# Split-precision (float32r) bias product, final chunk drained in three pieces, and a reorganised TensorE product schedule

A Trainium2 kernel in raw Bass, reviewed for correctness before it was run.

## The reference

~~~python
import numpy as np
import jax
import jax.numpy as jnp
def _softmax(x, axis=-1):
    return jax.nn.softmax(x, axis=axis)
def _gelu(x):
    return jax.nn.gelu(x, approximate=True)
def _silu(x):
    return jax.nn.silu(x)
def _sigmoid(x):
    return jax.nn.sigmoid(x)
def _layernorm(x, axis=-1, eps=1e-05):
    m = jnp.mean(x, axis=axis, keepdims=True)
    v = jnp.var(x, axis=axis, keepdims=True)
    return (x - m) / jnp.sqrt(v + eps)
def _scatter_add(tgt, idx, src, axis=0):
    return tgt.at[idx].add(src)
def _segment_sum(src, seg, n):
    return jax.ops.segment_sum(src, seg, n)
kernel_name = 'mk_cond_resid_d1_seqx_r2_babfcd'
def setup_inputs(seed: int=0):
    np.random.seed(seed)
    _w = jnp.asarray
    def _rec_inputs():
        import jax
        import jax.numpy as jnp
        _rk = jax.random.key(seed)
        x = 4.136e-05 + 0.9999 * jax.random.normal(jax.random.fold_in(_rk, 1), (128, 128, 512), jnp.float32)
        _lenS = 128 - jax.random.randint(jax.random.fold_in(_rk, 7), (128,), 0, max(1, 128 // 4) + 1, jnp.int32)
        _lenS2 = 128 - jax.random.randint(jax.random.fold_in(_rk, 8), (128,), 0, max(1, 128 // 4) + 1, jnp.int32)
        cond_1024 = -0.00499425 + 1.0058 * jax.random.normal(jax.random.fold_in(_rk, 11), (128, 512), jnp.float32)
        return (x, cond_1024)
    x, cond_1024 = _rec_inputs()
    def _L0_cond_setup():
        import jax, jax.numpy as jnp
        import numpy as np
        B, N, D, C = (32, 128, 512, 512)
        key = jax.random.key(seed)
        k1, k2, k3, k4 = jax.random.split(key, 4)
        scale = 1.0 / np.sqrt(D)
        return {'encoded_utterance': jax.random.normal(k1, (B, D), dtype=jnp.float32), 'element_embeddings': jax.random.normal(k2, (B, N, D), dtype=jnp.float32), 'weight_matrix': jax.random.normal(k3, (2 * D, C), dtype=jnp.float32) * scale, 'W_proj': jax.random.normal(k4, (D, D), dtype=jnp.float32) * scale, 'b_proj': jnp.zeros((D,), dtype=jnp.float32)}
    _L0_cond_all = _L0_cond_setup()
    _L0_cond_in = {k: v for k, v in _L0_cond_all.items() if k in ('weight_matrix', 'W_proj', 'b_proj')}
    del _L0_cond_all
    return {'x': x, 'cond_1024': cond_1024, 'L0_cond_weight_matrix': _L0_cond_in['weight_matrix'], 'L0_cond_W_proj': _L0_cond_in['W_proj'], 'L0_cond_b_proj': _L0_cond_in['b_proj']}
def reference(x, cond_1024, L0_cond_weight_matrix, L0_cond_W_proj, L0_cond_b_proj):
    import jax
    import jax.numpy as jnp
    def _L0_cond_ref(encoded_utterance, element_embeddings, weight_matrix, W_proj, b_proj):
        import jax, jax.numpy as jnp
        import numpy as np
        B, N, D, C = (32, 128, 512, 512)
        u = jax.nn.gelu(encoded_utterance @ W_proj + b_proj, approximate=False)
        W_u, W_e = (weight_matrix[:D], weight_matrix[D:])
        logits = (u @ W_u)[:, None, :] + jnp.einsum('bnd,dc->bnc', element_embeddings, W_e)
        return logits
    x = x + _L0_cond_ref(cond_1024, x, L0_cond_weight_matrix, L0_cond_W_proj, L0_cond_b_proj)
    return x
_drawn_inputs = setup_inputs
def setup_inputs(seed=0):
    import zlib
    import numpy as np
    out = dict(_drawn_inputs(seed))
    spreads = {'L0_cond_b_proj': (0.0, 0.1)}
    factors = {}
    for name, (base, spread) in spreads.items():
        noise = np.random.default_rng([zlib.crc32(name.encode()), seed]).standard_normal(out[name].shape)
        drawn = base * np.exp(spread * noise) if base else spread * noise
        out[name] = jnp.asarray(drawn.astype(out[name].dtype))
    for name, factor in factors.items():
        out[name] = (out[name] * factor).astype(out[name].dtype)
    return out
~~~

## The kernel before

This version passed the check below.

~~~python
from contextlib import ExitStack
import concourse.bass as bass
from concourse import mybir
F32 = mybir.dt.float32
F32R = mybir.dt.float32r
BF16 = mybir.dt.bfloat16
ALU = mybir.AluOpType
ACT = mybir.ActivationFunctionType
P = 128
Q = 32
NQ = P // Q
TILES_PER_CHUNK = 2
CHUNKS_PER_GROUP = 4
N_RAW = 2
N_SPLIT = 4
N_BANKS = 4
N_STORE = 4
LEAD = 4
DIRECT = 2
WARM_UP = (5, 0, 1)
def build_cond_residual(nc, x, cond, weight_matrix, w_proj, b_proj, out):
    B, N, D = x.shape
    C = weight_matrix.shape[1]
    assert B == P and D == C == 4 * P
    NJ = D // P
    NM = B // Q
    T = TILES_PER_CHUNK
    G = CHUNKS_PER_GROUP * T
    TILE = NM * P
    CHUNKS = N // T
    PER_TURN = N_RAW * CHUNKS_PER_GROUP
    TURNS = CHUNKS // PER_TURN
    assert T == 2 and PER_TURN % N_SPLIT == 0 and PER_TURN == 2 * N_STORE and N_BANKS == N_SPLIT
    assert DIRECT == 2 and N_BANKS >= DIRECT + 2
    w_u_dram = weight_matrix[0:D, :].rearrange("(p j) c -> p j c", j=NJ)
    w_e_dram = weight_matrix[D:2 * D, :].rearrange("(p j) c -> p j c", j=NJ)
    w_proj_dram = w_proj.rearrange("(p j) c -> p j c", j=NJ)
    b_proj_dram = b_proj.rearrange("(p j) -> p j", j=NJ)
    x_dram = x.rearrange("(i m) n (q w) -> q i m n w", m=NM, q=NQ)
    with ExitStack() as ctx:
        def sb(name, shape, dt=F32):
            return ctx.enter_context(nc.sbuf_tensor(name, shape, dt))
        def sem(name):
            return ctx.enter_context(nc.semaphore(name))
        x_raw = [sb(f"x_raw{s}", [P, G * TILE]) for s in range(N_RAW)]
        x_t = [sb(f"x_t{s}", [P, T, NJ, B]) for s in range(N_SPLIT)]
        x_hi = [sb(f"x_hi{s}", [P, T, NJ, B], F32R) for s in range(N_SPLIT)]
        x_lo = [sb(f"x_lo{s}", [P, T, NJ, B], F32R) for s in range(N_SPLIT)]
        y = [sb(f"y{s}", [P, 2 * T, C]) for s in range(N_STORE)]
        w_e = sb("w_e", [P, NJ, C])
        w_hi = sb("w_hi", [P, NJ, C], F32R)
        w_lo = sb("w_lo", [P, NJ, C], F32R)
        w_proj_sb = sb("w_proj_sb", [P, NJ, C])
        w_u = sb("w_u", [P, NJ, C])
        b_proj_sb = sb("b_proj_sb", [P, NJ])
        cond_sb = sb("cond_sb", [B, D])
        cond_t = sb("cond_t", [P, NJ, B])
        u_t = sb("u_t", [P, NJ, B])
        bias = sb("bias", [P, C])
        ident = sb("ident", [P, P])
        zeros = sb("zeros", [P, C], BF16)
        scratch = sb("scratch", [P, 1])
        banks = [ctx.enter_context(nc.psum_tensor(f"banks{s}", [P, T, C], F32)) for s in range(N_BANKS)]
        direct_psum = [banks[DIRECT][:, t, :].rearrange("p (j b) -> p j b", j=NJ) for t in range(T)]
        cond_psum = banks[N_BANKS - 1][:, 1, :].rearrange("p (j b) -> p j b", j=NJ)
        h_psum = banks[N_BANKS - 1][:, 0, :].rearrange("p (e b) -> p e b", e=NJ)
        bias_psum = banks[N_BANKS - 1][:, 1, :]
        cond_loaded = sem("cond_loaded")
        w_proj_loaded = sem("w_proj_loaded")
        b_proj_loaded = sem("b_proj_loaded")
        w_e_loaded = [sem(f"w_e_loaded{j}") for j in range(NJ)]
        w_u_loaded = sem("w_u_loaded")
        direct_loaded = [sem(f"direct_loaded{n}") for n in range(3)]
        first_blocks_loaded = [sem(f"first_blocks_loaded{n}") for n in range(2)]
        x_loaded = [sem(f"x_loaded{s}") for s in range(N_RAW)]
        zeros_ready = sem("zeros_ready")
        scratch_written = sem("scratch_written")
        ident_zeroed = sem("ident_zeroed")
        ident_ready = sem("ident_ready")
        cond_flipped = sem("cond_flipped")
        cond_ready = sem("cond_ready")
        h_ready = sem("h_ready")
        u_ready = sem("u_ready")
        bias_summed = sem("bias_summed")
        bias_ready = sem("bias_ready")
        w_diag_ready = sem("w_diag_ready")
        w_hi_ready = [sem(f"w_hi_ready{j}") for j in range(NJ)]
        w_lo_ready = [sem(f"w_lo_ready{j}") for j in range(NJ)]
        direct_flipped = sem("direct_flipped")
        direct_hi_ready = sem("direct_hi_ready")
        direct_lo_ready = sem("direct_lo_ready")
        turned = sem("turned")
        hi_ready = sem("hi_ready")
        lo_ready = sem("lo_ready")
        multiplied = sem("multiplied")
        last_multiplied = sem("last_multiplied")
        evacuated = sem("evacuated")
        last_evacuated = sem("last_evacuated")
        stored = [sem(f"stored{s}") for s in range(N_STORE)]
        last_stored = sem("last_stored")
        block = ctx.enter_context(nc.Block())
        LOADS = NQ * 16
        def raw_block(slot, tile, count):
            return x_raw[slot][:, tile * TILE:(tile + count) * TILE].rearrange(
                "p (m n w) -> p m n w", m=NM, n=count)
        direct = x_raw[0][:, 0:DIRECT * T * TILE].rearrange("p (n d) -> p n d", n=DIRECT * T)
        @block.sync
        def _(sp):
            def load_x(slot, n, tile, count, loaded):
                for q in range(NQ):
                    sp.dma_start(raw_block(slot, tile, count)[Q * q:Q * (q + 1)],
                                 x_dram[q, :, :, bass.ds(n, count), :]).then_inc(loaded, 16)
            def store(slot, n):
                sp.dma_start(out[:, bass.ds(n, 2 * T), :], y[slot][:, :, :]).then_inc(stored[slot], 16)
            def load_direct(n, tile, count):
                sp.dma_start(direct[:, tile:tile + count, :], x[:, tile:tile + count, :]).then_inc(direct_loaded[n], 16)
            def load_w_e(j):
                sp.dma_start(w_e[:, j, :], w_e_dram[:, j, :]).then_inc(w_e_loaded[j], 16)
            load_direct(0, 0, 1)
            load_direct(1, 1, 1)
            for j in range(NJ):
                load_w_e(j)
            load_direct(2, T, T)
            sp.dma_start(cond_sb[:, :], cond).then_inc(cond_loaded, 16)
            sp.dma_start(w_proj_sb[:, :, :], w_proj_dram).then_inc(w_proj_loaded, 16)
            sp.dma_start(b_proj_sb[:, :], b_proj_dram).then_inc(b_proj_loaded, 16)
            load_x(0, DIRECT * T, DIRECT * T, T, first_blocks_loaded[0])
            sp.dma_start(w_u[:, :, :], w_u_dram).then_inc(w_u_loaded, 16)
            load_x(0, (DIRECT + 1) * T, (DIRECT + 1) * T, T, first_blocks_loaded[1])
            load_x(1, G, 0, G, x_loaded[1])
            def turn(it, first, last):
                for s in range(N_RAW):
                    chunk = it * PER_TURN + s * CHUNKS_PER_GROUP
                    if not last:
                        sp.wait_ge(turned, chunk + CHUNKS_PER_GROUP - DIRECT)
                        if first and s == 0:
                            sp.wait_ge(direct_flipped, DIRECT * T)
                        load_x(s, (chunk + PER_TURN) * T, 0, G, x_loaded[s])
                    if not (first and s == 0):
                        sp.wait_ge(evacuated, chunk)
                        store((2 * s - 1) % N_STORE, (chunk - 2) * T)
                    sp.wait_ge(evacuated, chunk + 2)
                    store(2 * s, chunk * T)
            turn(0, True, False)
            with sp.Fori(1, TURNS - 1) as it:
                turn(it, False, False)
            turn(TURNS - 1, False, True)
            sp.wait_ge(evacuated, CHUNKS - 1)
            sp.dma_start(out[:, N - 2 * T:N - T, :], y[N_STORE - 1][:, 0:T, :]).then_inc(last_stored, 16)
            for t in range(T):
                sp.wait_ge(last_evacuated, t + 1)
                sp.dma_start(out[:, N - T + t, :], y[N_STORE - 1][:, T + t, :]).then_inc(last_stored, 16)
            for s in range(N_STORE - 1):
                sp.wait_ge(stored[s], 16 * TURNS)
            sp.wait_ge(stored[N_STORE - 1], 16 * (TURNS - 1))
            sp.wait_ge(last_stored, 16 * (T + 1))
        @block.gpsimd
        def _(pool):
            pool.memset(ident[:, :], 0.0).then_inc(ident_zeroed, 1)
            pool.wait_ge(ident_zeroed, 1)
            pool.affine_select(out=ident[:, :], in_=ident[:, :], compare_op=ALU.not_equal, fill=1.0,
                               base=0, pattern=[[-1, P]], channel_multiplier=1).then_inc(ident_ready, 1)
            pool.wait_ge(ident_ready, 1)
            for j in range(NJ):
                pool.wait_ge(w_e_loaded[j], 16)
                diag = w_e[:, j, :].rearrange("p (a r) -> p a r", r=NJ)[:, :, j]
                pool.tensor_tensor(diag, diag, ident[:, :], ALU.add).then_inc(w_diag_ready, 1)
            def lo(chunk, s, first):
                pool.wait_ge(hi_ready, chunk + 1 - DIRECT)
                if not first:
                    pool.wait_ge(multiplied, chunk - N_SPLIT + 1)
                pool.tensor_tensor(x_lo[s][:, :, :, :], x_t[s][:, :, :, :], x_hi[s][:, :, :, :].bitcast(F32),
                                   ALU.subtract).then_inc(lo_ready, 1)
            for c in range(DIRECT, N_SPLIT):
                lo(c, c, True)
            with pool.Fori(1, CHUNKS // N_SPLIT) as it:
                for s in range(N_SPLIT):
                    lo(it * N_SPLIT + s, s, False)
        @block.scalar
        def _(act):
            def direct_hi(n):
                act.wait_ge(direct_flipped, n + 1)
                act.copy(x_hi[n // T][:, n % T, :, :], direct_psum[n % T]).then_inc(direct_hi_ready, 1)
            act.wait_ge(zeros_ready, 1)
            act.copy(scratch[:, :], zeros[:, 0:1]).then_inc(scratch_written, 1)
            for n in range(T):
                direct_hi(n)
            for j in range(1, NJ):
                act.wait_ge(w_diag_ready, j + 1)
                act.copy(w_hi[:, j, :], w_e[:, j, :]).then_inc(w_hi_ready[j], 1)
            for n in range(T, DIRECT * T):
                direct_hi(n)
            def hi(chunk, s, first):
                act.wait_ge(turned, chunk + 1 - DIRECT)
                if not first:
                    act.wait_ge(multiplied, chunk - N_SPLIT + 1)
                act.copy(x_hi[s][:, :, :, :], x_t[s][:, :, :, :]).then_inc(hi_ready, 1)
            hi(2, 2, True)
            act.wait_ge(h_ready, 1)
            act.wait_ge(b_proj_loaded, 16)
            for e in range(NJ):
                last = act.activation(u_t[:, e, :], h_psum[:, e, :], ACT.Gelu, bias=b_proj_sb[:, e:e + 1])
            last.then_inc(u_ready, 1)
            for c in range(3, N_SPLIT):
                hi(c, c, True)
            with act.Fori(1, CHUNKS // N_SPLIT) as it:
                for s in range(N_SPLIT):
                    hi(it * N_SPLIT + s, s, False)
        @block.vector
        def _(dve):
            def transpose(out_, in_):
                return dve.transpose(out_.rearrange("p j (i m) -> p m j i", m=NM),
                                     in_.rearrange("p m (k j) -> p m j k", k=Q))
            def transpose_chunk(chunk, c, raw, first):
                if not first:
                    dve.wait_ge(lo_ready, chunk - N_SPLIT + 1 - DIRECT)
                for t in range(T):
                    last = transpose(x_t[c % N_SPLIT][:, t, :, :], raw[:, :, t, :])
                last.then_inc(turned, 1)
            def evacuate(it, c, first):
                dve.wait_ge(multiplied, it * PER_TURN + c + 1)
                if c % 2 == 0 and not first:
                    dve.wait_ge(stored[c // 2], 16 * it)
                dve.tensor_tensor(y[c // 2][:, c % 2 * T:(c % 2 + 1) * T, :], banks[c % N_BANKS][:, :, :],
                                  bias[:, :].unsqueeze(1).to_broadcast([P, T, C]), ALU.add).then_inc(evacuated, 1)
            dve.memset(zeros[:, :], 0.0).then_inc(zeros_ready, 1)
            def direct_lo(n):
                dve.wait_ge(direct_hi_ready, n + 1)
                dve.tensor_tensor(x_lo[n // T][:, n % T, :, :], direct_psum[n % T],
                                  x_hi[n // T][:, n % T, :, :].bitcast(F32), ALU.subtract).then_inc(direct_lo_ready, 1)
            dve.wait_ge(w_diag_ready, 1)
            dve.tensor_copy(w_hi[:, 0, :], w_e[:, 0, :]).then_inc(w_hi_ready[0], 1)
            for n in range(T):
                direct_lo(n)
            for j in range(NJ):
                dve.wait_ge(w_hi_ready[j], 1)
                dve.tensor_tensor(w_lo[:, j, :], w_e[:, j, :], w_hi[:, j, :].bitcast(F32),
                                  ALU.subtract).then_inc(w_lo_ready[j], 1)
            for n in range(T, DIRECT * T):
                direct_lo(n)
            dve.wait_ge(cond_flipped, 1)
            dve.tensor_copy(cond_t[:, :, :], cond_psum).then_inc(cond_ready, 1)
            for c in range(DIRECT, LEAD + 1):
                if c < N_SPLIT:
                    dve.wait_ge(first_blocks_loaded[c - DIRECT], LOADS)
                    transpose_chunk(c, c, raw_block(0, c * T, T), True)
                else:
                    dve.wait_ge(x_loaded[1], LOADS)
                    transpose_chunk(c, c, raw_block(1, 0, G)[:, :, 0:T, :], True)
            dve.wait_ge(bias_summed, 1)
            dve.tensor_copy(bias[:, :], bias_psum).then_inc(bias_ready, 1)
            dve.wait_ge(bias_ready, 1)
            def turn(it, first, last):
                for c in range(PER_TURN):
                    ahead = c + LEAD
                    if not (last and ahead >= PER_TURN) and not (first and ahead <= LEAD):
                        group, at = divmod(ahead % PER_TURN, CHUNKS_PER_GROUP)
                        if at == 0:
                            dve.wait_ge(x_loaded[group], (it + 1) * LOADS)
                        raw = raw_block(group, 0, G)[:, :, at * T:(at + 1) * T, :]
                        transpose_chunk(it * PER_TURN + ahead, ahead % PER_TURN, raw, first and ahead < N_SPLIT + DIRECT)
                    if not (last and c == PER_TURN - 1):
                        evacuate(it, c, first)
            turn(0, True, False)
            with dve.Fori(1, TURNS - 1) as it:
                turn(it, False, False)
            turn(TURNS - 1, False, True)
            for t in range(T):
                dve.wait_ge(last_multiplied, t + 1)
                dve.tensor_tensor(y[N_STORE - 1][:, T + t, :], banks[N_BANKS - 1][:, t, :], bias[:, :],
                                  ALU.add).then_inc(last_evacuated, 1)
        @block.tensor
        def _(pe):
            def warm_up(n):
                for _ in range(n):
                    pe.matmul(banks[N_BANKS - 1][:, 0, :], zeros[:, 0:P], zeros[:, :], start=True, stop=True)
            def flip(psum, rows, done):
                for j in range(NJ):
                    last = pe.transpose(psum[:, j, :], rows.rearrange("b (p j) -> b j p", j=NJ)[:, j, :], ident[:, :])
                last.then_inc(done, 1)
            pe.wait_ge(zeros_ready, 1)
            pe.wait_ge(ident_ready, 1)
            for t in range(T):
                warm_up(WARM_UP[t])
                pe.wait_ge(direct_loaded[t], 16)
                flip(direct_psum[t], direct[:, t, :], direct_flipped)
            def product(bank, a, b, j, first=False, last=False):
                return pe.matmul(bank, a[:, j, :], b[:, j, :], start=first, stop=last)
            warm_up(WARM_UP[T])
            for j in range(NJ + 1):
                if j < NJ:
                    pe.wait_ge(w_hi_ready[j], 1)
                    for t in range(T):
                        if j == 0:
                            pe.wait_ge(direct_hi_ready, t + 1)
                        product(banks[0][:, t, :], x_hi[0][:, t], w_hi, j, first=(j == 0))
                    for t in range(T):
                        if j == 0:
                            pe.wait_ge(direct_lo_ready, t + 1)
                        product(banks[0][:, t, :], x_lo[0][:, t], w_hi, j)
                if j > 0:
                    pe.wait_ge(w_lo_ready[j - 1], 1)
                    for t in range(T):
                        last = product(banks[0][:, t, :], x_hi[0][:, t], w_lo, j - 1, last=(j == NJ))
                if j == NJ - 2:
                    pe.wait_ge(direct_loaded[2], 16)
                    for t in range(T):
                        flip(direct_psum[t], direct[:, T + t, :], direct_flipped)
            last.then_inc(multiplied, 1)
            pe.wait_ge(cond_loaded, 16)
            flip(cond_psum, cond_sb[:, :], cond_flipped)
            def products(chunk, s, first, by_tile=False):
                if isinstance(chunk, int) and chunk < DIRECT:
                    pe.wait_ge(direct_lo_ready, DIRECT * T)
                else:
                    pe.wait_ge(lo_ready, chunk + 1 - DIRECT)
                if not first:
                    pe.wait_ge(evacuated, chunk - N_BANKS + 1)
                for t in range(T):
                    if first and s == N_BANKS - 1 and t == 1:
                        pe.wait_ge(bias_ready, 1)
                    for j in range(NJ):
                        product(banks[s][:, t, :], x_hi[s][:, t], w_hi, j, first=(j == 0))
                        product(banks[s][:, t, :], x_hi[s][:, t], w_lo, j)
                        last = product(banks[s][:, t, :], x_lo[s][:, t], w_hi, j, last=(j == NJ - 1))
                    if by_tile:
                        last.then_inc(last_multiplied, 1)
                if not by_tile:
                    last.then_inc(multiplied, 1)
            products(1, 1, True)
            pe.wait_ge(cond_ready, 1)
            pe.wait_ge(w_proj_loaded, 16)
            w_proj_cols = w_proj_sb[:, :, :].rearrange("p j (d e) -> p j e d", e=NJ)
            for e in range(NJ):
                for j in range(NJ):
                    last = pe.matmul(h_psum[:, e, :], w_proj_cols[:, j, e, :], cond_t[:, j, :],
                                     start=(j == 0), stop=(j == NJ - 1))
            last.then_inc(h_ready, 1)
            products(2, 2, True)
            pe.wait_ge(u_ready, 1)
            pe.wait_ge(w_u_loaded, 16)
            for e in range(NJ):
                last = pe.matmul(bias_psum, u_t[:, e, :], w_u[:, e, :], start=(e == 0), stop=(e == NJ - 1))
            last.then_inc(bias_summed, 1)
            products(3, 3, True)
            with pe.Fori(1, CHUNKS // N_SPLIT - 1) as it:
                for s in range(N_SPLIT):
                    products(it * N_SPLIT + s, s, False)
            for c in range(CHUNKS - N_SPLIT, CHUNKS):
                products(c, c % N_SPLIT, False, by_tile=(c == CHUNKS - 1))
_INS = ["x", "cond_1024", "L0_cond_weight_matrix", "L0_cond_W_proj", "L0_cond_b_proj"]
def kernel(**inputs):
    import numpy as np
    import concourse.bacc as bacc
    from concourse.bass_utils import run_bass_kernel_spmd
    nc = bacc.Bacc("TRN2", target_bir_lowering=False, num_devices=1)
    arrays, args = {}, []
    for name in _INS:
        a = np.ascontiguousarray(inputs[name])
        arrays[f"in_{name}"] = a
        args.append(nc.dram_tensor(f"in_{name}", a.shape, mybir.dt.from_np(a.dtype), kind="ExternalInput").ap())
    out = nc.dram_tensor("out", inputs["x"].shape, F32, kind="ExternalOutput").ap()
    build_cond_residual(nc, *args, out)
    result = run_bass_kernel_spmd(nc, [arrays], core_ids=[0])
    return result.results[0]["out"]
~~~

## The change

The version replaces the plain fp32 bias matmul with the three-pass float32r scheme already used for the main product, splitting `u_t` and `w_u` into high and low parts on ScalarE and VectorE. It shortens the kernel's tail by cutting the last chunk into a full tile and two half tiles, with the final half in an already drained PSUM bank so that multiply, evacuation and store overlap. It loads the first slice of `w_e` ahead of x and puts all warm-up matmuls at the start. The TensorE product code is rewritten around `three_passes` and a generator, with each wait written out at its call site.

~~~diff
--- before.py
+++ after.py
@@ -16,9 +16,9 @@
 N_BANKS = 4
 N_STORE = 4
 LEAD = 4
 DIRECT = 2
-WARM_UP = (5, 0, 1)
+WARM_UP = (6, 0, 0)
 def build_cond_residual(nc, x, cond, weight_matrix, w_proj, b_proj, out):
     B, N, D = x.shape
     C = weight_matrix.shape[1]
     assert B == P and D == C == 4 * P
@@ -30,8 +30,9 @@
     CHUNKS = N // T
     PER_TURN = N_RAW * CHUNKS_PER_GROUP
     TURNS = CHUNKS // PER_TURN
     assert T == 2 and PER_TURN % N_SPLIT == 0 and PER_TURN == 2 * N_STORE and N_BANKS == N_SPLIT
+    PIECES = [(t, slice(0, C)) for t in range(T - 1)] + [(T - 1, slice(0, C // 2)), (T - 1, slice(C // 2, C))]
     assert DIRECT == 2 and N_BANKS >= DIRECT + 2
     w_u_dram = weight_matrix[0:D, :].rearrange("(p j) c -> p j c", j=NJ)
     w_e_dram = weight_matrix[D:2 * D, :].rearrange("(p j) c -> p j c", j=NJ)
     w_proj_dram = w_proj.rearrange("(p j) c -> p j c", j=NJ)
@@ -54,14 +55,19 @@
         w_u = sb("w_u", [P, NJ, C])
         b_proj_sb = sb("b_proj_sb", [P, NJ])
         cond_sb = sb("cond_sb", [B, D])
         cond_t = sb("cond_t", [P, NJ, B])
+        w_u_hi = sb("w_u_hi", [P, NJ, C], F32R)
+        w_u_lo = sb("w_u_lo", [P, NJ, C], F32R)
         u_t = sb("u_t", [P, NJ, B])
+        u_hi = sb("u_hi", [P, NJ, B], F32R)
+        u_lo = sb("u_lo", [P, NJ, B], F32R)
         bias = sb("bias", [P, C])
         ident = sb("ident", [P, P])
         zeros = sb("zeros", [P, C], BF16)
         scratch = sb("scratch", [P, 1])
         banks = [ctx.enter_context(nc.psum_tensor(f"banks{s}", [P, T, C], F32)) for s in range(N_BANKS)]
+        piece_psum = [banks[N_BANKS - 1][:, t, cols] for t, cols in PIECES[:T]] + [banks[0][:, 0, PIECES[T][1]]]
         direct_psum = [banks[DIRECT][:, t, :].rearrange("p (j b) -> p j b", j=NJ) for t in range(T)]
         cond_psum = banks[N_BANKS - 1][:, 1, :].rearrange("p (j b) -> p j b", j=NJ)
         h_psum = banks[N_BANKS - 1][:, 0, :].rearrange("p (e b) -> p e b", e=NJ)
         bias_psum = banks[N_BANKS - 1][:, 1, :]
@@ -80,8 +86,12 @@
         cond_flipped = sem("cond_flipped")
         cond_ready = sem("cond_ready")
         h_ready = sem("h_ready")
         u_ready = sem("u_ready")
+        u_hi_ready = sem("u_hi_ready")
+        u_lo_ready = sem("u_lo_ready")
+        w_u_hi_ready = sem("w_u_hi_ready")
+        w_u_lo_ready = sem("w_u_lo_ready")
         bias_summed = sem("bias_summed")
         bias_ready = sem("bias_ready")
         w_diag_ready = sem("w_diag_ready")
         w_hi_ready = [sem(f"w_hi_ready{j}") for j in range(NJ)]
@@ -115,11 +125,12 @@
             def load_direct(n, tile, count):
                 sp.dma_start(direct[:, tile:tile + count, :], x[:, tile:tile + count, :]).then_inc(direct_loaded[n], 16)
             def load_w_e(j):
                 sp.dma_start(w_e[:, j, :], w_e_dram[:, j, :]).then_inc(w_e_loaded[j], 16)
+            load_w_e(0)
             load_direct(0, 0, 1)
             load_direct(1, 1, 1)
-            for j in range(NJ):
+            for j in range(1, NJ):
                 load_w_e(j)
             load_direct(2, T, T)
             sp.dma_start(cond_sb[:, :], cond).then_inc(cond_loaded, 16)
             sp.dma_start(w_proj_sb[:, :, :], w_proj_dram).then_inc(w_proj_loaded, 16)
@@ -146,15 +157,15 @@
                 turn(it, False, False)
             turn(TURNS - 1, False, True)
             sp.wait_ge(evacuated, CHUNKS - 1)
             sp.dma_start(out[:, N - 2 * T:N - T, :], y[N_STORE - 1][:, 0:T, :]).then_inc(last_stored, 16)
-            for t in range(T):
-                sp.wait_ge(last_evacuated, t + 1)
-                sp.dma_start(out[:, N - T + t, :], y[N_STORE - 1][:, T + t, :]).then_inc(last_stored, 16)
+            for n, (t, cols) in enumerate(PIECES):
+                sp.wait_ge(last_evacuated, n + 1)
+                sp.dma_start(out[:, N - T + t, cols], y[N_STORE - 1][:, T + t, cols]).then_inc(last_stored, 16)
             for s in range(N_STORE - 1):
                 sp.wait_ge(stored[s], 16 * TURNS)
             sp.wait_ge(stored[N_STORE - 1], 16 * (TURNS - 1))
-            sp.wait_ge(last_stored, 16 * (T + 1))
+            sp.wait_ge(last_stored, 16 * (1 + len(PIECES)))
         @block.gpsimd
         def _(pool):
             pool.memset(ident[:, :], 0.0).then_inc(ident_zeroed, 1)
             pool.wait_ge(ident_zeroed, 1)
@@ -195,13 +206,17 @@
                 if not first:
                     act.wait_ge(multiplied, chunk - N_SPLIT + 1)
                 act.copy(x_hi[s][:, :, :, :], x_t[s][:, :, :, :]).then_inc(hi_ready, 1)
             hi(2, 2, True)
+            act.wait_ge(w_u_loaded, 16)
+            act.copy(w_u_hi[:, :, :], w_u[:, :, :]).then_inc(w_u_hi_ready, 1)
             act.wait_ge(h_ready, 1)
             act.wait_ge(b_proj_loaded, 16)
             for e in range(NJ):
                 last = act.activation(u_t[:, e, :], h_psum[:, e, :], ACT.Gelu, bias=b_proj_sb[:, e:e + 1])
             last.then_inc(u_ready, 1)
+            act.wait_ge(u_ready, 1)
+            act.copy(u_hi[:, :, :], u_t[:, :, :]).then_inc(u_hi_ready, 1)
             for c in range(3, N_SPLIT):
                 hi(c, c, True)
             with act.Fori(1, CHUNKS // N_SPLIT) as it:
                 for s in range(N_SPLIT):
@@ -244,10 +259,16 @@
                 if c < N_SPLIT:
                     dve.wait_ge(first_blocks_loaded[c - DIRECT], LOADS)
                     transpose_chunk(c, c, raw_block(0, c * T, T), True)
                 else:
+                    dve.wait_ge(w_u_hi_ready, 1)
+                    dve.tensor_tensor(w_u_lo[:, :, :], w_u[:, :, :], w_u_hi[:, :, :].bitcast(F32),
+                                      ALU.subtract).then_inc(w_u_lo_ready, 1)
                     dve.wait_ge(x_loaded[1], LOADS)
                     transpose_chunk(c, c, raw_block(1, 0, G)[:, :, 0:T, :], True)
+            dve.wait_ge(u_hi_ready, 1)
+            dve.tensor_tensor(u_lo[:, :, :], u_t[:, :, :], u_hi[:, :, :].bitcast(F32),
+                              ALU.subtract).then_inc(u_lo_ready, 1)
             dve.wait_ge(bias_summed, 1)
             dve.tensor_copy(bias[:, :], bias_psum).then_inc(bias_ready, 1)
             dve.wait_ge(bias_ready, 1)
             def turn(it, first, last):
@@ -264,11 +285,11 @@
             turn(0, True, False)
             with dve.Fori(1, TURNS - 1) as it:
                 turn(it, False, False)
             turn(TURNS - 1, False, True)
-            for t in range(T):
-                dve.wait_ge(last_multiplied, t + 1)
-                dve.tensor_tensor(y[N_STORE - 1][:, T + t, :], banks[N_BANKS - 1][:, t, :], bias[:, :],
+            for n, (t, cols) in enumerate(PIECES):
+                dve.wait_ge(last_multiplied, n + 1)
+                dve.tensor_tensor(y[N_STORE - 1][:, T + t, cols], piece_psum[n], bias[:, cols],
                                   ALU.add).then_inc(last_evacuated, 1)
         @block.tensor
         def _(pe):
             def warm_up(n):
@@ -308,47 +329,60 @@
                         flip(direct_psum[t], direct[:, T + t, :], direct_flipped)
             last.then_inc(multiplied, 1)
             pe.wait_ge(cond_loaded, 16)
             flip(cond_psum, cond_sb[:, :], cond_flipped)
-            def products(chunk, s, first, by_tile=False):
-                if isinstance(chunk, int) and chunk < DIRECT:
-                    pe.wait_ge(direct_lo_ready, DIRECT * T)
-                else:
-                    pe.wait_ge(lo_ready, chunk + 1 - DIRECT)
-                if not first:
-                    pe.wait_ge(evacuated, chunk - N_BANKS + 1)
+            def three_passes(bank, a_hi, a_lo, b_hi, b_lo, cols=slice(0, C)):
+                for j in range(NJ):
+                    pe.matmul(bank, a_hi[:, j, :], b_hi[:, j, cols], start=(j == 0), stop=False)
+                    pe.matmul(bank, a_hi[:, j, :], b_lo[:, j, cols], start=False, stop=False)
+                    last = pe.matmul(bank, a_lo[:, j, :], b_hi[:, j, cols], start=False, stop=(j == NJ - 1))
+                return last
+            def products(s):
                 for t in range(T):
-                    if first and s == N_BANKS - 1 and t == 1:
-                        pe.wait_ge(bias_ready, 1)
-                    for j in range(NJ):
-                        product(banks[s][:, t, :], x_hi[s][:, t], w_hi, j, first=(j == 0))
-                        product(banks[s][:, t, :], x_hi[s][:, t], w_lo, j)
-                        last = product(banks[s][:, t, :], x_lo[s][:, t], w_hi, j, last=(j == NJ - 1))
-                    if by_tile:
-                        last.then_inc(last_multiplied, 1)
-                if not by_tile:
-                    last.then_inc(multiplied, 1)
-            products(1, 1, True)
+                    yield three_passes(banks[s][:, t, :], x_hi[s][:, t], x_lo[s][:, t], w_hi, w_lo)
+            pe.wait_ge(direct_lo_ready, DIRECT * T)
+            *_, last = products(1)
+            last.then_inc(multiplied, 1)
             pe.wait_ge(cond_ready, 1)
             pe.wait_ge(w_proj_loaded, 16)
             w_proj_cols = w_proj_sb[:, :, :].rearrange("p j (d e) -> p j e d", e=NJ)
             for e in range(NJ):
                 for j in range(NJ):
                     last = pe.matmul(h_psum[:, e, :], w_proj_cols[:, j, e, :], cond_t[:, j, :],
                                      start=(j == 0), stop=(j == NJ - 1))
             last.then_inc(h_ready, 1)
-            products(2, 2, True)
-            pe.wait_ge(u_ready, 1)
-            pe.wait_ge(w_u_loaded, 16)
-            for e in range(NJ):
-                last = pe.matmul(bias_psum, u_t[:, e, :], w_u[:, e, :], start=(e == 0), stop=(e == NJ - 1))
-            last.then_inc(bias_summed, 1)
-            products(3, 3, True)
+            pe.wait_ge(lo_ready, 1)
+            *_, last = products(2)
+            last.then_inc(multiplied, 1)
+            pe.wait_ge(w_u_hi_ready, 1)
+            pe.wait_ge(w_u_lo_ready, 1)
+            pe.wait_ge(u_hi_ready, 1)
+            pe.wait_ge(u_lo_ready, 1)
+            three_passes(bias_psum, u_hi, u_lo, w_u_hi, w_u_lo).then_inc(bias_summed, 1)
+            pe.wait_ge(lo_ready, 2)
+            for t, last in enumerate(products(3)):
+                if t == 0:
+                    pe.wait_ge(bias_ready, 1)
+            last.then_inc(multiplied, 1)
             with pe.Fori(1, CHUNKS // N_SPLIT - 1) as it:
                 for s in range(N_SPLIT):
-                    products(it * N_SPLIT + s, s, False)
-            for c in range(CHUNKS - N_SPLIT, CHUNKS):
-                products(c, c % N_SPLIT, False, by_tile=(c == CHUNKS - 1))
+                    pe.wait_ge(lo_ready, it * N_SPLIT + s + 1 - DIRECT)
+                    pe.wait_ge(evacuated, it * N_SPLIT + s + 1 - N_BANKS)
+                    *_, last = products(s)
+                    last.then_inc(multiplied, 1)
+            for c in range(CHUNKS - N_SPLIT, CHUNKS - 1):
+                pe.wait_ge(lo_ready, c + 1 - DIRECT)
+                pe.wait_ge(evacuated, c + 1 - N_BANKS)
+                *_, last = products(c % N_SPLIT)
+                last.then_inc(multiplied, 1)
+            pe.wait_ge(lo_ready, CHUNKS - DIRECT)
+            pe.wait_ge(evacuated, CHUNKS - N_BANKS)
+            s = N_SPLIT - 1
+            for n, (t, cols) in enumerate(PIECES):
+                if n == T:
+                    pe.wait_ge(evacuated, CHUNKS - N_BANKS + 1)
+                three_passes(piece_psum[n], x_hi[s][:, t], x_lo[s][:, t], w_hi, w_lo,
+                             cols).then_inc(last_multiplied, 1)
 _INS = ["x", "cond_1024", "L0_cond_weight_matrix", "L0_cond_W_proj", "L0_cond_b_proj"]
 def kernel(**inputs):
     import numpy as np
     import concourse.bacc as bacc
~~~

## The check

The check is the build for the chip, then a run in the instruction-level simulator with its race detector on. The run must end, and the outputs must be finite and agree with the reference within bounds. The ways it can end:

A. it passes
B. a data race: two accesses to the same memory (SBUF, PSUM or DRAM) that nothing orders, a PSUM bank conflict among them
C. a semaphore race: a wait that different increments can meet, or an increment or clear that is not ordered with a wait and can change what the wait sees
D. deadlock or hang: instructions wait on each other for ever, whether the build finds the cycle, the simulator stops, or the run times out
E. NaN or inf turns up in an output or on the way
F. wrong values: finite, but they differ from the reference by more than the check allows
G. a read of memory that was never written or still holds another tile's data, or an access out of bounds
H. the build refuses the kernel: no space, an operand or instruction that the hardware rules do not allow, or a check of the builder such as low-precision accumulation
I. the chip stops the program with an error

## The review, before the run

**PSUM in the tail (least trusted).** `PIECES` is (0, 0:512), (1, 0:256), (1, 256:512).
- `piece_psum` puts the first two in `banks[3]` tiles 0 and 1. The third is `banks[0][:, 0, 256:512]`.
- `banks[3]` last held chunk 59. TensorE waits `evacuated >= CHUNKS - N_BANKS` = 60, so chunks 0..59 are drained.
- `banks[0]` last held chunk 60. The third piece waits `CHUNKS - N_BANKS + 1` = 61, so chunk 60 is drained before `start=True` clears that bank's written-bits.
- While VectorE reads one piece, TensorE writes a different 2 KiB bank: bank 7 against bank 6, then bank 0 against bank 7. Had the third piece stayed in `banks[3][:, 1]`, it would have shared a bank with the read of the second.
- VectorE reads only columns that were written. Shapes agree: 512, 256 and 256 columns against `bias[:, cols]` and `y[N_STORE - 1][:, T + t, cols]`.

**Tail counts.** Chunks 0..62 increment `multiplied`, giving 63.
- VectorE's last ordinary wait is 7*8+6+1 = 63. ScalarE and GpSimd need at most 60.
- `evacuated` ends at 63, which is what SP waits for.
- `last_multiplied` and `last_evacuated` each reach 3, against waits of 1, 2, 3.
- `last_stored` gets 1+3 DMAs, or 64, and the wait is `16 * (1 + len(PIECES))` = 64.
- The store of the first half of `y[3][:, 3, :]` is disjoint from VectorE's write of the second half.

**Generator order.** `*_, last = products(s)` exhausts the generator, so both tiles are issued and `last` is the final matmul of tile 1. In `for t, last in enumerate(products(3))`, tile 0 is issued before the body runs. `pe.wait_ge(bias_ready, 1)` therefore lands between tiles 0 and 1. Tile 1 overwrites `bias_psum` only after VectorE has copied it.

**Bias path.**
- `w_u_hi` is written after `w_u_loaded`. VectorE reads `w_u` and `w_u_hi` after `w_u_hi_ready`, which carries the load's order transitively.
- `u_hi` is copied after ScalarE waits on its own `u_ready`. `u_lo` follows `u_hi_ready`.
- TensorE waits for all four operands before `three_passes(bias_psum, ...)`.
- The direct TensorE wait on `u_ready` is gone. It also protected `h_psum`, which `products(3)` tile 0 overwrites. `u_hi_ready` comes after the Gelu reads in ScalarE order, so that protection remains.
- `bias_psum` shares its bank with `cond_psum`, whose reader is covered by the earlier `cond_ready` wait.

**Deadlock.** VectorE emits `w_u_lo_ready` and `u_lo_ready` before it waits on `bias_summed`. ScalarE's `w_u_hi` needs only `turned >= 1` and a DMA that SP issues without any wait. `h_ready` needs `cond_ready`, which VectorE emits before the chunk 2 transpose. `hi(3)` now runs after `u_hi`, and TensorE needs `lo_ready >= 2` only after the bias product. No cycle closes.

**Main loop.** `it` runs 1..14, covering chunks 4..59. The waits are `lo_ready >= chunk - 1` and `evacuated >= chunk - 3`, as before. Chunks 60..62 use the same formulas. Chunk 1 waits `direct_lo_ready` 4. Chunks 2 and 3 wait `lo_ready` 1 and 2.

**Early reorder.** Each `w_e` slice and direct load keeps its own semaphore, so issuing `load_w_e(0)` first changes no count. Six warm-ups write `banks[3][:, 0]` before anything there is live.

**Space.** SBUF per partition is x_raw 32 KiB, x_t, x_hi and x_lo 48, y 32, the old weights 40, small tensors about 9.5, and the new tensors 20. The total is about 181.5 KiB, inside the roughly 208 KiB that the Trainium skill's SBUF page gives as usable on trn2. PSUM stays at eight banks.

**Operands and numerics.** Each new float32r operand comes from a float32r-typed copy or subtract, the pattern already used for `w_hi` and `w_lo`. Every matmul writes at most 512 columns in one bank. The bias drops only the lo×lo term, as the main product does.

Chances: A 92%, B 2%, C 1%, D 1.5%, E 0.5%, F 1%, G 0.5%, H 1%, I 0.5%.
Forecast: A

## The result

The version passed the check.

## An earlier try

An earlier version of this change failed with a data race:

~~~text
PsumBankConflict: PSUM bank conflict (core 0): DVE READ(banks3) and the earlier PE WRITE(banks3) both use PSUM bank 7, partitions 0-31, and nothing orders them: the earlier instruction is PE instruction #1602 and engine DVE is only synchronized with PE instructions through #1590. Two engines may not access one 2048-byte PSUM bank within the same 32-partition quadrant at the same time, reads included and whether or not their bytes overlap (here partitions 0-127 on PE and 0-127 on DVE): the bank is one single-ported RAM per partition and the hardware does not arbitrate. On trn2 the NEFF runs to completion and NRT reports TRAINIUM_NC_ERROR_TYPE_PSUM_COLLISION (NRT_EXEC_COMPLETED_WITH_ERR, code 1004), a colliding read can return corrupted data and a colliding Activation or DVE write is mostly dropped; measured for every pairing of a PE write, an Activation read or write and a DVE read or write in one block, clean across quadrants and across banks. Order the two with a semaphore wait, or put them on different banks. (neuron-cc's scheduler fences such pairs, in a pass concourse does not run; Tile serializes the accesses to each PSUM bank.)
[cut]
~~~

From that version to this one:

~~~diff
--- before.py
+++ after.py
@@ -66,6 +66,7 @@
         zeros = sb("zeros", [P, C], BF16)
         scratch = sb("scratch", [P, 1])
         banks = [ctx.enter_context(nc.psum_tensor(f"banks{s}", [P, T, C], F32)) for s in range(N_BANKS)]
+        piece_psum = [banks[N_BANKS - 1][:, t, cols] for t, cols in PIECES[:T]] + [banks[0][:, 0, PIECES[T][1]]]
         direct_psum = [banks[DIRECT][:, t, :].rearrange("p (j b) -> p j b", j=NJ) for t in range(T)]
         cond_psum = banks[N_BANKS - 1][:, 1, :].rearrange("p (j b) -> p j b", j=NJ)
         h_psum = banks[N_BANKS - 1][:, 0, :].rearrange("p (e b) -> p e b", e=NJ)
@@ -287,7 +288,7 @@
             turn(TURNS - 1, False, True)
             for n, (t, cols) in enumerate(PIECES):
                 dve.wait_ge(last_multiplied, n + 1)
-                dve.tensor_tensor(y[N_STORE - 1][:, T + t, cols], banks[N_BANKS - 1][:, t, cols], bias[:, cols],
+                dve.tensor_tensor(y[N_STORE - 1][:, T + t, cols], piece_psum[n], bias[:, cols],
                                   ALU.add).then_inc(last_evacuated, 1)
         @block.tensor
         def _(pe):
@@ -376,8 +377,10 @@
             pe.wait_ge(lo_ready, CHUNKS - DIRECT)
             pe.wait_ge(evacuated, CHUNKS - N_BANKS)
             s = N_SPLIT - 1
-            for t, cols in PIECES:
-                three_passes(banks[s][:, t, cols], x_hi[s][:, t], x_lo[s][:, t], w_hi, w_lo,
+            for n, (t, cols) in enumerate(PIECES):
+                if n == T:
+                    pe.wait_ge(evacuated, CHUNKS - N_BANKS + 1)
+                three_passes(piece_psum[n], x_hi[s][:, t], x_lo[s][:, t], w_hi, w_lo,
                              cols).then_inc(last_multiplied, 1)
 _INS = ["x", "cond_1024", "L0_cond_weight_matrix", "L0_cond_W_proj", "L0_cond_b_proj"]
 def kernel(**inputs):
~~~

## Which parts matter

Each of these was run through the same check:

- the change without its part at lines 204 to 250 (from `for c in range(3, N_SPLIT):`) of the kernel before: deadlocked ("DeadlockException: Deadlock detected! / simulate(): machine quiescent with 6 timeline(s) still parked — deadlock: /   core 0 I-248: parked on SemWait { wait: SyncWait { sync_type: semaphore, id: 142, ant_name: Some("hi_ready"), wait_mode: sem_ge_reg, wait_value: None, wait_reg: Some("Pool_tmp_237") }, receive_overhead_ns: 8 }")
- the change without its part at lines 268 to 350 (from `for t in range(T):`) of the kernel before: deadlocked ("DeadlockException: Deadlock detected! / simulate(): machine quiescent with 5 timeline(s) still parked — deadlock: /   core 0 I-206: parked on SemWait { wait: SyncWait { sync_type: semaphore, id: 147, ant_name: Some("last_evacuated"), wait_mode: sem_ge_imm, wait_value: Some(3), wait_reg: None }, receive_overhead_ns: 0 }")

## Why

**The last half tile.** `PIECES` makes three groups: tile 0, then columns 0:256 and 256:512 of tile 1. The earlier try wrote both halves into `banks[N_BANKS - 1][:, t, cols]`, so both lay in PSUM bank 7. VectorE read the first half after `last_multiplied` reached 2, while TensorE went on to the second half.

The detector reported exactly that pair. The PE write was #1602, and VectorE was synchronised only through #1590. The gap of 12 equals one `three_passes`, 4 slices times 3 matmuls. The columns were disjoint, but the bank and the partitions were shared, and that is what counts.

`piece_psum` now sends the third group to `banks[0][:, 0, 256:512]`. The three pieces lie in three banks, and the check passes.

**Reuse of `banks[0]`.** That bank last held chunk 60. `evacuated >= CHUNKS - N_BANKS` is 60 and covers chunks 0 to 59 only. The wait `lo_ready >= CHUNKS - DIRECT` does not help, because VectorE transposes chunk 63 at `c == 3` of the last turn, before it evacuates even chunk 59. What orders chunk 60's read before the new write is `pe.wait_ge(evacuated, CHUNKS - N_BANKS + 1)`, which is 61. Leaving it out would leave that read and that write unordered (not run).

**The tail counts.** Three pieces give three increments of `last_multiplied` and `last_evacuated`, and `last_stored` reaches 64. The part from `for t in range(T):` covers VectorE's tail and TensorE's rewritten product code. When it was left out, the old code of both engines gave two increments of `last_multiplied` and of `last_evacuated`. SP, further down the chain, waited for 3, and the run stopped with that wait parked.

**The bias chain.** TensorE needs four operands before `three_passes(bias_psum, ...)`. On VectorE, the subtracts that raise `w_u_lo_ready` and `u_lo_ready` stand before `dve.wait_ge(bias_summed, 1)`.

The run without the part at lines 204 to 250 fits this chain. Those lines cover the `u_hi` copy and both subtracts. By the code, TensorE then stops at `w_u_lo_ready`, and VectorE reaches `bias_summed` and stops there. Chunk 5 is never transposed, so ScalarE cannot raise `hi_ready` past 3 (chunks 2, 3, 4). GpSimd in its loop needs 4 for chunk 5. The message shows `hi_ready` parked in a register wait; the engines above it are inferred from the code. Moving the `u_lo` subtract below the `bias_summed` wait would close a similar cycle (not run).

**Generator order.** In `for t, last in enumerate(products(3))` the body runs after tile 0 is issued and before tile 1. So `bias_ready` stands ahead of the matmuls that overwrite `bias_psum`. Consuming the generator whole before waiting would let tile 1 overwrite the bank while VectorE may still be copying it (not run).

**The dropped `u_ready` wait on TensorE.** It kept `products(3)` tile 0 off `h_psum` until Gelu had read it. `u_hi_ready` replaces it, because ScalarE copies `u_hi` only after its own `act.wait_ge(u_ready, 1)`.

**What is not settled.** The part runs show that the producer and consumer halves of the change must travel together. They do not isolate the wait for 61 or the `bias_ready` placement. No run gives the size of the numerical error or any saving in time.

## On a chip

The bank collision of the earlier try is measured on silicon in the Trainium skill's PSUM page, and every accumulation group built with `pe.matmul` here opens with `start=True`, so written-bits left by a previous kernel do not affect those sums; the flags that `pe.transpose` sets are not shown. Nothing shown settles the chip's own rounding of float32r in the three-pass products, or whether the split tail and the new warm-up order save time.

## The review in hindsight

The forecast was right. The deciding step was treating the two halves of the last tile as one bank: "Had the third piece stayed in `banks[3][:, 1]`, it would have shared a bank with the read of the second." That is the fault the earlier try was stopped for.

The review then checked the new home of the third piece, 61 against chunk 60, rather than stopping at "a different 2 KiB bank". It also counted `last_evacuated` to 3 and placed both low-part subtracts before `bias_summed`. These are the two links that the part runs broke. Its reading of the generator, with the `bias_ready` wait between tiles, agrees with the pass but was not isolated by a run. No real flaw stands out.

## What to carry to other kernels

When an output tile is split so that evacuation overlaps the multiply, count 2 KiB PSUM banks and not columns: disjoint halves of one bank still conflict when one engine reads while another writes. If a piece moves to another bank, find the last access to that bank by another engine and check that the writer waits for a count that covers it. When the number of pieces changes, change every increment and wait along the chain together, since one missing increment parks the last waiter for ever. For a new operand chain, check that each producer stands before any wait that depends on its consumer.
